# A change to a kernel

A Trainium2 kernel in Tile. Each change is traced through the code before it is run; then its result is given, and at the end why.

## The inputs

The reference program's inputs, by name, type and shape:

~~~text
L0_attn_x: float32 [16, 256, 256]
L0_attn_wq: float32 [256, 256]
L0_attn_wk: float32 [64, 256]
L0_attn_wv: float32 [64, 256]
L0_attn_wo: float32 [256, 256]
L0_ffn_Wr: float32 [8, 256]
L0_ffn_Wg: float32 [8, 256, 128]
L0_ffn_Wu: float32 [8, 256, 128]
L0_ffn_Wd: float32 [8, 128, 256]
L0_ffn_Wg_s: float32 [256, 128]
L0_ffn_Wu_s: float32 [256, 128]
L0_ffn_Wd_s: float32 [128, 256]
L1_attn_qkv_w: float32 [3072, 256]
L1_attn_g_w: float32 [2048, 256]
L1_attn_b_w: float32 [16, 256]
L1_attn_gk_w: float32 [16, 256]
L1_attn_conv_w: float32 [3072, 4]
L1_attn_out_norm_w: float32 [128]
L1_attn_o_w: float32 [256, 2048]
L1_ffn_lut: float32 [16]
L1_ffn_gate_idx: int32 [688, 256]
L1_ffn_up_idx: int32 [688, 256]
L1_ffn_down_idx: int32 [256, 688]
~~~

## The kernel

This version passes the check below. Parts that the changes do not touch are left out, as marked.

~~~python
from contextlib import ExitStack
from itertools import cycle
import numpy as np
import concourse.bass as bass
import concourse.tile as tile
from concourse import mybir
from concourse._compat import with_exitstack
F32 = mybir.dt.float32
I32 = mybir.dt.int32
U8 = mybir.dt.uint8
F16 = mybir.dt.float16
BF16 = mybir.dt.bfloat16
F32R = mybir.dt.float32r
AF = mybir.ActivationFunctionType
ALU = mybir.AluOpType
AX = mybir.AxisListType
PSUM = bass.MemoryType.PSUM
DRAM = bass.MemoryType.DRAM
P = 128
B, S, D = 16, 256, 256
NT = B * S // P
NSB = NT // 4
EPS = 1e-5
# ... lines 24 to 27 left out
G = H1 // KV1
LEVELS = (2, 4, 8, 16, 32)
XS = 2.0**12
SMALL = 2.0**-40
WS, NS, OS, HS = 2.0**13, 2.0**10, 20.0, 0.5
PS0_BUFS = {"s": 3, "m": 3, "e": 1, "y": 1}
PS0_ROLE = {"s": "s", "t": "s", "p": "m", "n": "s", "v": "m", "o": "m", "r": "s", "e": "e", "y": "y", "l": "m", "g": "m"}
PS_BUFS = {"pr": 2, "fr": 3, "bk": 3}
INTER1, NLUT = 688, 16
LOOKED_UP = (("gidx", INTER1, D), ("uidx", INTER1, D), ("didx", D, INTER1))
FC = [(i * P, min(P, INTER1 - i * P)) for i in range((INTER1 + P - 1) // P)]
def bcast(ap, axis, n):
    shape = list(ap.shape)
    shape.insert(axis, n)
    return ap.unsqueeze(axis).to_broadcast(shape)
def weave(*parts):
    turns = sorted((lo + (hi - lo) * (k + 0.5) / n, at, g) for at, (g, n, lo, hi) in enumerate((*x, 0, 1)[:4] if len(x) == 2 else x for x in parts) if g is not None for k in range(n))
    for _, _, g in turns:
        next(g, None)
@with_exitstack
def kernel_body(ctx: ExitStack, tc: tile.TileContext, a, out):
    nc = tc.nc
    PE, ACT, DVE, POOL = nc.tensor, nc.scalar, nc.vector, nc.gpsimd
    persist = ctx.enter_context(tc.tile_pool(name="persist", bufs=1))
    dram = ctx.enter_context(tc.tile_pool(name="scratch", bufs=1, space=DRAM))
    psum = None
    ident = persist.tile([P, P], F32, tag="ident", name="ident")
    nc.sync.dma_start(out=ident, in_=a["ident"])
    x = persist.tile([P, NT, D], F32, tag="x", name="x")
    def load_x(tiles):
        nc.sync.dma_start(
            out=x[:, tiles.start : tiles.stop, :],
            in_=a["x"][P * tiles.start : P * tiles.stop, :].rearrange("(n p) d -> p n d", p=P),
        )
    load_x(slice(0, 2))
    neghalf = persist.tile([P, 16], F32, tag="neghalf", name="neghalf")
    POOL.memset(neghalf, -0.5)
    def rsqrt_(t, n):
        POOL.tensor_tensor(t, t, neghalf[:, :n], ALU.pow)
    identh = persist.tile([P, P], F16, tag="identh", name="identh")
    DVE.tensor_copy(identh, ident)
    def normed(pool, name, tiles, xn, scale):
        n = len(tiles)
        st = pool.tile([P, 4, 6], F32, tag="ln_st", name=f"st_{name}", bufs=2)
        mv = pool.tile([P, 4, 2], F32, tag="ln_mv", name=f"mv_{name}", bufs=2)
        rs, shift = (pool.tile([P, 4], F32, tag=f"ln_{k}", name=f"{k}_{name}", bufs=2)[:, :n] for k in ("rs", "shift"))
# ... lines 74 to 83 left out
    def halve(pair, src):
        ACT.copy(pair[0], src)
        DVE.tensor_tensor(pair[1], src, pair[0].bitcast(F32) if pair[0].dtype == F32R else pair[0], ALU.subtract)
    def three(ps, l, r):
        todo = [(c, m, n) for c in range(2) for m, n in ((0, 0), (0, 1), (1, 0))]
        for k, (c, m, n) in enumerate(todo):
            PE.matmul(ps, lhsT=l[m][:, c], rhs=r[n][:, c], start=k == 0, stop=k == len(todo) - 1)
    def normed_pair(pool, tiles, tag, bufs, bank, dt=F32R, scale=1):
        n, nm = len(tiles), f"{tag}_{tiles[0]}"
        xn = pool.tile([P, n, D], F32, tag="ln_xn", name=f"xn_{nm}", bufs=1)
        normed(pool, nm, tiles, [xn[:, i] for i in range(n)], scale)
        pair = [pool.tile([P, 2, n * P], dt, tag=f"{tag}{m}", name=f"{tag}{m}_{nm}", bufs=bufs) for m in range(2)]
# ... lines 96 to 103 left out
    ones = persist.tile([P, P], F32, tag="ones", name="ones")
    POOL.memset(ones, 1.0)
    def greatest_of(p, bank, ts, name, sizes=()):
        n = len(ts)
        m = p.tile([P, n], F32, tag="mx", name=f"mx_{name}", bufs=2)
        for k, parts in enumerate(ts):
            mk = p.tile([P, len(parts)], F32, tag=f"mk{k}", name=f"mk_{name}_{k}", bufs=2)
# ... lines 111 to 119 left out
        mt = p.tile([n, 1], F32, tag="mt", name=f"mt_{name}", bufs=2)
        DVE.tensor_reduce(mt, pm[:n, :P], AX.X, ALU.max)
        diag = p.tile([n, n], F32, tag="diag", name=f"diag_{name}", bufs=2)
# ... lines 123 to 125 left out
        out = p.tile([P, n], F32, tag="most", name=f"most_{name}", bufs=2)
        DVE.tensor_scalar(out, pb[:, :n], 1e-12, None, ALU.max)
        return out
    def scales(p, most, name, bufs=2):
        n = most.shape[-1]
        up, down = (p.tile([P, n], F32, tag=f"{k}_{name[:2]}", name=f"{k}_{name}", bufs=bufs) for k in ("up", "down"))
        DVE.reciprocal(up, most)
        DVE.tensor_scalar(up, up, WS, None, ALU.mult)
        DVE.tensor_scalar(down, most, 1.0 / (WS * NS), None, ALU.mult)
        return up, down
    def split(pair, t, scale):
        ACT.activation(pair[0], t, AF.Copy, scale=scale)
        DVE.scalar_tensor_tensor(pair[1], t, scale, pair[0], ALU.mult, ALU.subtract)
    def ahead(stage, loads):
        left = [stage(*l) for l in loads[:1]]
        def take(use):
            left.extend(stage(*l) for l in loads[len(left) : len(left) + 1])
            take.at += 1
            return left[take.at - 1]
        take.at = 0
        return take
    def now(g):
        while True:
            try:
                next(g)
            except StopIteration as e:
                return e.value
    wl = {k: dram.tile([cols, rows], F32, tag=f"wl_{k}", name=f"wl_{k}") for k, rows, cols in LOOKED_UP}
    def lookups(pool, bank):
        R, L = P // NLUT, 688
        def small(n, shape, dt=F32):
            return pool.tile([P] + shape, dt, tag=f"lk_{n}", name=f"lk_{n}", bufs=1)
# ... lines 158 to 169 left out
        for name in wl:
            flat[name] = dram.tile([P, 2 * L], BF16, tag=f"ix_{name}", name=f"ix_{name}")
            src = a[name].rearrange("(p m) -> p m", p=P)
            for at in range(0, 2 * L, L):
                ix = pool.tile([P, L], I32, tag="lk_w", name=f"ix_{name}_{at}", bufs=1)
                xb = pool.tile([P, L], BF16, tag="lk_o", name=f"xb_{name}_{at}")
# ... lines 176 to 179 left out
        for name, rows, cols in LOOKED_UP:
            n = rows // R
            for c in range(0, cols, P):
                m = min(P, cols - c)
                src = flat[name].rearrange("p m -> (p m)")[c * rows : (c + m) * rows].rearrange("(r m) -> r m", r=R)
                w = pool.tile([P, L], F32, tag="lk_w", name=f"lk_w_{name}_{c}", bufs=1)[:m, :rows].rearrange("p (r n) -> p r n", r=R)
                step = L // m
                for k0 in range(0, n, step):
                    ks = min(step, n - k0)
                    xb = pool.tile([P, L], BF16, tag="lk_x", name=f"xr_{name}_{c}_{k0}")[:, : ks * m]
                    nc.sync.dma_start(out=xb, in_=bcast(src[:, k0 * m : (k0 + ks) * m], 0, NLUT))
                    hot = pool.tile([P, L], BF16, tag="lk_o", name=f"hot_{name}_{c}_{k0}")[:, : ks * m]
# ... lines 192 to 199 left out
    conv = persist.tile([P, 24, 4], F32, tag="conv", name="conv")
    onw, onw_size, most_conv = (persist.tile([P, 1], F32, tag=n, name=n) for n in ("onw", "onw_size", "most_conv"))
    beta = persist.tile([P, NT, H1], F32, tag="beta", name="beta")
    xd = [[dram.tile([P, 2, 512], F16, tag=f"xd{s}_{n}", name=f"xd{s}_{n}") for n in range(2)] for s in range(NSB)]
    al_d, dc_d = (dram.tile([NT, H1, P], F32, tag=n, name=n) for n in ("al_d", "dc_d"))
    ws = {}
    halves = lambda k, cols=slice(None): [a[k][c * P : (c + 1) * P, cols] for c in range(2)]
    def weights(j, p, one, stage, early=False):
        home = persist if j % 2 == 0 else p
        tile = lambda name, shape, dt=F32: home.tile([P] + shape, dt, tag=name, name=f"{name}_{j}", bufs=1)
        at_once = lambda name, srcs: [lambda use, n=n, src=src: stage(f"{name}_{use}_{n}", src) for n, src in enumerate(srcs)]
        wqkv = [tile(f"wqkv{n}", [2, (G + 2) * P], F16) for n in range(2)]
        blocks = [(slice(G * j * P, G * (j + 1) * P), slice(0, G * P))]
        blocks += [(slice(at * P, (at + 1) * P), slice(to * P, (to + 1) * P)) for at, to in ((H1 + j, G), (H1 + KV1 + j, G + 1))]
# ... lines 214 to 227 left out
        for n, (at, to, m) in enumerate(((G * j, 0, G), (H1 + j, G, 1), (H1 + KV1 + j, G + 1, 1))):
# ... lines 229 to 235 left out
        ws[j] = dict(wqkv=wqkv, cv=cv, sv=sv)
        wg = [tile(f"wga{n}", [2, G * P], F16) for n in range(2)]
        wo = [tile(f"woa{n}", [G, D], F16) for n in range(2)]
        parts = sources(f"g{j}", of_g)
        most = yield from greatest_of(p, one, [parts[:2], parts[2:]], f"g_{j}", [(1, onw_size)])
# ... lines 241 to 252 left out
    def gates(p, one):
# ... lines 254 to 256 left out
        st = p.tile([P, 2, 2 * H1], F32, tag="bgk", name="st_bgk", bufs=1)
# ... lines 258 to 261 left out
        bgk = [p.tile([P, 2, 2 * H1], F16, tag=f"bgk{n}", name=f"bgk{n}", bufs=1) for n in range(2)]
        split(bgk, st, up[:, 0:1])
        def of(bs):
            n, h = 2 * len(bs), 2 * len(bs) * H1
            nm = bs[0]
            xT = normed_pair(p, range(2 * nm, 2 * nm + n), "xT3", 1, one, F16, NS)
            for k, b in enumerate(bs):
                for d, t in zip(xd[b // 2], xT):
# ... lines 270 to 274 left out
            parts = p.tile([P, 512], F32, tag="e32", name=f"ga_{nm}", bufs=3)[:, : 8 * h].rearrange("p (k i n) -> p k i n", k=4, i=n)
# ... lines 276 to 287 left out
            gd = p.tile([P, 4 * H1], F32, tag="gd", name=f"gd_{nm}", bufs=1)[:, :h]
# ... lines 289 to 292 left out
            al, dc = p.tile([P, 512], F32, tag="e32", name=f"al_{nm}", bufs=3)[:h, : 2 * P].rearrange("p (n t) -> n p t", n=2)
# ... lines 294 to 300 left out
    def layer0(l0):
        wpool = l0.enter_context(tc.tile_pool(name="w0", bufs=1))
        p = l0.enter_context(tc.tile_pool(name="a", bufs=2))
        def bank(name, tag, dt=F32):
            return psum.tile([P, 512 if dt == F32 else 1024], dt, tag=PS0_ROLE[tag], name=name, bufs=PS0_BUFS[PS0_ROLE[tag]])
        def load(name, shape, src, queue=nc.scalar):
            t = wpool.tile(list(shape), F32, tag=name, name=f"w_{name}")
            queue.dma_start(out=t, in_=src)
            return t
        def load_pair(name, shape, srcs):
            pair = [wpool.tile([P] + list(shape), F32R, tag=f"{name}{m}", name=f"w_{name}{m}") for m in range(2)]
            for n, (at, src) in enumerate(srcs):
                hi, lo = (at(t) for t in pair)
                st = p.tile([P, 512], F32, tag="e32", name=f"st_{name}_{n}", bufs=3)
                st = st[:, : hi.shape[1] * hi.shape[2]].rearrange("p (c n) -> p c n", c=hi.shape[1])
                nc.sync.dma_start(out=st, in_=src)
                halve((hi, lo), st)
            return pair
# ... lines 319 to 323 left out
        for n in ("cmask", "cmaskT"):
            st = p.tile([P, P], F32, tag="t1", name=f"st_{n}", bufs=1)
            nc.sync.dma_start(out=st, in_=a[n])
            mb.append(wpool.tile([P, P], BF16, tag=n, name=f"w_{n}"))
            DVE.tensor_copy(mb[-1], st)
        identb = wpool.tile([P, P], BF16, tag="identb", name="identb")
        DVE.tensor_copy(identb, ident)
        Qt, Kt, V, qd, kd = [], [], [], [], []
        zero, one_ = (p.tile([P, S], BF16, tag=f"h{n}", name=k) for n, k in enumerate(("zero", "one")))
        POOL.memset(zero, 0.0)
        POOL.memset(one_, 1.0)
        for n in range(3):
            Qt.append(wpool.tile([P, 4, 4, 2, P], BF16, tag=f"Qt{n}", name=f"Qt{n}"))
            Kt.append(wpool.tile([P, 2, 4, S], BF16, tag=f"Kt{n}", name=f"Kt{n}"))
# ... lines 338 to 342 left out
            qd.append(dram.tile([51, 2, 16 * S], BF16, tag=f"qd{n}", name=f"qd{n}"))
            kd.append(dram.tile([6, 8, 2, 2, 4 * S], BF16, tag=f"kd{n}", name=f"kd{n}"))
            nc.sync.dma_start(out=qd[n][48:].rearrange("n f (h t) -> (n f h) t", t=S), in_=zero[:96])
        for n in range(4):
            V.append(wpool.tile([P, 2, KV0, 25], BF16, tag=f"V{n}", name=f"V{n}"))
            POOL.memset(V[n][:, :, :, 0:1], 1.0)
        def prepare(b):
# ... lines 350 to 353 left out
            t1 = p.tile([P, 3, S], F32, tag="t1", name=f"t1_{b}", bufs=1)
            both = p.tile([P, 9 * S // 2], F32, tag="both", name=f"both_{b}", bufs=1)
            t2 = both[:, : 3 * S].rearrange("p (n t) -> p n t", n=3)
            def two(k, n0):
                ps = bank(f"{k}_{b}", "p").rearrange("p (n t) -> p n t", n=2)
                for n in range(2):
                    three(ps[:, n], [t[:, :, (n0 + n) * P : (n0 + n + 1) * P] for t in wqkv], xT)
                return ps
# ... lines 362 to 367 left out
            kv = p.tile([P, S], F32, tag="kv", name=f"kv_{b}", bufs=1)
# ... lines 369 to 393 left out
            vf = p.tile([P, 2, KV0, 8], F32, tag="sums", name=f"vf_{b}", bufs=1)
# ... lines 395 to 401 left out
        def greatest(b):
# ... lines 403 to 409 left out
            nm = p.tile([P, 2, 32], F32, tag="nm", name=f"nm_{b}")
# ... lines 411 to 426 left out
            np_ = p.tile([P, 2, 3, 32], BF16, tag="np", name=f"np_{b}", bufs=1)
            rest = p.tile([P, 2, 32], F32, tag="nr", name=f"nr_{b}", bufs=1)
# ... lines 429 to 435 left out
            nt = p.tile([96, S], BF16, tag="nt", name=f"nt_{b}", bufs=1)
            DVE.tensor_copy(nt, pt[:96, :S])
            nd = dram.tile([96, S], BF16, tag="nd", name=f"nd_{b}", bufs=2)
# ... lines 439 to 443 left out
        def attention(b):
            qt, kt, v = Qt[b % 3], Kt[b % 3], V[b % 4]
            on = p.tile([P, 2, D], F32, tag="on", name=f"on_{b}", bufs=1)
            def weights(g):
                g2, half = g // 2, g % 2
                eh, el = [], []
                for n, (k, i) in enumerate(((0, 0), (0, 1), (1, 1))):
# ... lines 451 to 454 left out
                    e32 = p.tile([P, 4, P], F32, tag="e32", name=f"e32_{b}_{g}_{n}", bufs=3)
                    ACT.activation(e32, ps, AF.Exp, scale=SC0)
                    for name, es in (("eh", eh), ("el", el)):
                        es.append(p.tile([P, 4, P], F16, tag=name, name=f"{name}_{b}_{g}_{n}", bufs=5))
# ... lines 459 to 462 left out
            def values(g, eh, el, po):
# ... lines 464 to 471 left out
                sums = p.tile([P, 2, 8, 8], F32, tag="sums", name=f"sums_{b}_{g}", bufs=1)
# ... lines 473 to 488 left out
            oT = [p.tile([P, 2, S], F32R, tag=f"oT{m}", name=f"oT{m}_{b}", bufs=1) for m in range(2)]
# ... lines 490 to 501 left out
        def route(bs, xT):
# ... lines 503 to 505 left out
            lT = p.tile([P, 512], F32, tag="e32", name=f"lT_{b}", bufs=3)[:NE, :T]
# ... lines 507 to 511 left out
            def small(k, w=NE):
                return p.tile([P, 4, w], F32, tag=f"rt_{k}", name=f"rt_{k}_{b}", bufs=1)[:, :n]
# ... lines 514 to 541 left out
            cT = p.tile([P, 512], F32, tag="e32", name=f"cT_{b}", bufs=3)[:NE, :T]
            ACT.copy(cT, pc[:NE, :T])
            cd = dram.tile([NE, 2 * S], F32, tag="cd", name=f"cd_{b}", bufs=2)
# ... lines 545 to 547 left out
        def ready(bs):
            xT = normed_pair(p, range(2 * bs[0], 2 * bs[-1] + 2), "xT2", 2, lambda n: bank(n, "r"), F16, NS)
            yield
            cd = yield from route(bs, xT)
            for k, b in enumerate(bs):
                at = slice(k * S, (k + 1) * S)
                routed[b] = [t[:, :, at] for t in xT], cd[:, at]
            yield
        def experts(b):
# ... lines 557 to 560 left out
            def fetch(e):
                if e < NE:
                    cbs[e] = p.tile([P, S], F32, tag="cb", name=f"cb_{b}_{e}", bufs=3)
                    nc.sync.dma_start(out=cbs[e], in_=bcast(comb[e], 0, P))
            def up(e):
# ... lines 566 to 569 left out
                h = p.tile([P, S], F32, tag="h", name=f"h_{b}_{e}")
# ... lines 571 to 576 left out
                pair = [p.tile([P, S], F16, tag=f"h{m}", name=f"h{m}_{b}_{e}") for m in range(2)]
# ... lines 578 to 581 left out
            def down(e, pair):
                for i in range(2):
                    for k, (m, n) in enumerate(((0, 0), (0, 1), (1, 0))):
                        PE.matmul(
                            y[:, i], lhsT=pair[m][:, i * P : (i + 1) * P], rhs=wd[n][:, e, :],
                            start=e == order[0] and i == k == 0, stop=e == order[-1] and i == 1 and k == 2)
# ... lines 588 to 598 left out
        def pieces(name, rearr):
            return [(name, rearr(a[name][e : e + 2])) for e in range(0, NE, 2)] + [(name, rearr(a[f"{name}_s"].unsqueeze(0)))]
        def bring(name, src):
            t = p.tile([P, 512], F32, tag="st", name=f"st_{name}_{src.offset}")
            t = t[:, : src.shape[1] * src.shape[2]].rearrange("p (c n) -> p c n", c=src.shape[1])
            nc.sync.dma_start(out=t, in_=src)
            return t
# ... lines 606 to 608 left out
        half_down, y_down = (wpool.tile([P, 1], F32, tag=n, name=n) for n in ("half_down", "y_down"))
        experts_down = []
        def pair_of(name, shape):
            return [wpool.tile([P] + shape, F16, tag=f"{name}{m}", name=f"w_{name}{m}") for m in range(2)]
# ... lines 613 to 615 left out
            loads = [l for part in srcs for l in part] + [part[n] for n in order for part in srcs]
            take = ahead(bring, loads)
            most = yield from greatest_of(p, lambda n: bank(n, "r"), [[take] * len(part) for part in srcs] + [[lambda use: wr32]], "experts")
            up_, down = scales(wpool, most, "experts", 1)
            experts_down.append(down)
            DVE.tensor_scalar(half_down, down[:, 0:1], 0.5, None, ALU.mult)
            DVE.tensor_tensor(y_down, most[:, 0:1], most[:, 1:2], ALU.mult)
            DVE.scalar_tensor_tensor(y_down, y_down, 1.0 / (HS * WS), most[:, 2:3], ALU.mult, ALU.mult)
            split(wr, wr32, up_[:, 3:4])
            for n in order:
                for k, w in enumerate((wg, wu, wd)):
                    at = [t[:, 2 * n : min(2 * n + 2, NE + 1)] for t in w]
                    split(at if k == 2 else [t.rearrange("p e c n -> p (e c) n") for t in at], take("split"), up_[:, k : k + 1])
                    yield
        of = []
        def ready_gates():
            of.append((yield from gates(p, lambda n: bank(n, "g"))))
        def to_gates(bs):
            yield from of[0](bs)
        def stage(name, src):
            t = p.tile([P, 512], F32, tag="st", name=f"st_{name}")[:, : src.shape[-1]]
            nc.sync.dma_start(out=t, in_=src)
            return t
        STREAMS = ((prepare, 7, -3.4, -2.4), (greatest, 26, -1.7, -0.55), (attention, 34, 0, 0.9))
        TOGETHER = [(0,)] + [(b, b + 1) for b in range(1, B - 3, 2)] + [(b,) for b in range(B - 3, B)]
        READY, EXPERTS, GATES = (5, 1.15, 1.5), (28, 1.5, 2.4), (3, 3.3, 3.8)
        TAIL = {
            B - 4: ((1.15, 1.5), (1.5, 2.35), (3.2, 3.6)), B - 3: ((1.3, 1.6), (2.2, 2.95), (2.95, 3.2)),
            B - 2: ((1.25, 1.5), (1.95, 2.6), (2.6, 2.8)), B - 1: ((0.97, 1.15), (1.6, 2.2), (2.2, 2.4))}
        LOOK, LOAD, EXW, GTW = (120, 1, 16), (26, 5, 16), (31, -2.4, 1), (3, 1, 1.2)
        todo = [(make(b), n, b + lo, b + hi) for b in range(B) for make, n, lo, hi in STREAMS]
        for bs in TOGETHER:
            b, n = bs[-1], len(bs)
            (r0, r1), (e0, e1), (g0, g1) = TAIL[b] if b in TAIL else (READY[1:], EXPERTS[1:], GATES[1:])
            todo.append((ready(bs), READY[0], b + r0, b + r1))
            for k in range(n):
                at = b + e0 + k * (e1 - e0)
                todo.append((experts(bs[k]), EXPERTS[0], at, at + e1 - e0))
            todo.append((to_gates(bs), GATES[0], b + g0, b + g1))
        weave(*todo, (lookups(p, lambda n: bank(n, "l")), *LOOK), (weights(0, p, lambda n: bank(n, "g"), stage, True), *LOAD), (expert_weights(), *EXW), (ready_gates(), *GTW))
    def attention1(l1):
        gated_delta(tc, l1, a, x, ident, identh, ones, psum, (xd, al_d, dc_d, beta), ws, weights, rsqrt_)
    def ffn(l3):
        wpool = l3.enter_context(tc.tile_pool(name="w3", bufs=1))
        p = l3.enter_context(tc.tile_pool(name="c", bufs=2))
        NF, tags = len(FC), {"g": 2, "u": 2, "y": 2, "t": 2}
        def bank(name, tag):
            return psum.tile([P, 512], F32, tag=tag, name=name, bufs=tags[tag])
        def pairs(name, shape):
            return [wpool.tile([P] + shape, F32R, tag=f"{name}{m}", name=f"{name}{m}") for m in range(2)]
        wg1, wu1, wd1 = pairs("wg1", [2, NF * P]), pairs("wu1", [2, NF * P]), pairs("wd1", [NF, D])
        for pair, k in ((wg1, "gidx"), (wu1, "uidx")):
            for c in range(2):
                t = p.tile([P, NF * P], F32, tag="st", name=f"st_{k}_{c}")
                POOL.memset(t[:, INTER1:], 0.0)
                nc.sync.dma_start(out=t[:, :INTER1], in_=wl[k][c * P : (c + 1) * P, :])
                halve([w[:, c] for w in pair], t)
        t = p.tile([P, NF, D], F32, tag="std", name="std", bufs=1)
        POOL.memset(t[:, NF - 1, :], 0.0)
        for n, (r0, rows) in enumerate(FC):
            nc.sync.dma_start(out=t[:rows, n, :], in_=wl["didx"][r0 : r0 + rows, :])
        halve(wd1, t)
        def up(s, xT, h):
            for n in range(NF):
                pg, pu = bank(f"fg_{s}_{n}", "g"), bank(f"fu_{s}_{n}", "u")
                for ps, w in ((pg, wg1), (pu, wu1)):
                    three(ps, [t[:, :, n * P : (n + 1) * P] for t in w], xT)
                sg = p.tile([P, 512], F32, tag="sg1", name=f"sg1_{s}_{n}", bufs=3)
                ACT.activation(sg, pg, AF.Silu)
                DVE.tensor_tensor(sg, sg, pu, ALU.mult)
                ACT.copy(h[0][:, n, :], sg)
                POOL.tensor_tensor(h[1][:, n, :], sg, h[0][:, n, :].bitcast(F32), ALU.subtract)
                yield
        def down(s, h):
            y = p.tile([P, 4, D], F32, tag="y", name=f"y_{s}")
            for i2 in range(2):
                py = bank(f"fy_{s}_{i2}", "y").rearrange("p (i n) -> p i n", i=2)
                for i in range(2):
                    at = slice((2 * i2 + i) * P, (2 * i2 + i + 1) * P)
                    todo = [(n, m, o) for n in range(NF) for m, o in ((0, 0), (0, 1), (1, 0))]
                    for k, (n, m, o) in enumerate(todo):
                        PE.matmul(py[:, i, :], lhsT=h[m][:, n, at], rhs=wd1[o][:, n, :], start=k == 0, stop=k == len(todo) - 1)
                    if i == 0:
                        yield
                DVE.tensor_tensor(y[:, 2 * i2 : 2 * i2 + 2], x[:, 4 * s + 2 * i2 : 4 * s + 2 * i2 + 2, :], py, ALU.add)
                yield
            nc.sync.dma_start(out=out[512 * s : 512 * (s + 1), :].rearrange("(n p) d -> p n d", p=P), in_=y)
        ahead = lambda s: normed_pair(p, range(4 * s, 4 * s + 4), "xT4", 2, lambda n: bank(n, "t"))
        xT, last = ahead(0), None
        for s in range(NSB):
            now = xT
            h = [p.tile([P, NF, 512], F32R, tag=f"h{m}", name=f"h{m}_{s}") for m in range(2)]
            weave((up(s, now, h), NF), (last, 5))
            xT = ahead(s + 1) if s + 1 < NSB else None
            last = down(s, h)
        for _ in last:
            pass
    for phase in (layer0, attention1, ffn):
        with ExitStack() as stack:
            psum = stack.enter_context(tc.tile_pool(name=f"ps_{phase.__name__}", bufs=1, space=PSUM))
            phase(stack)
def gated_delta(tc, ctx, a, x, ident, identh, ones, psum, made, ws, weights, rsqrt_):
    nc = tc.nc
    PE, ACT, DVE, POOL = nc.tensor, nc.scalar, nc.vector, nc.gpsimd
    xd, al_d, dc_d, beta = made
    wp = ctx.enter_context(tc.tile_pool(name="w2", bufs=1))
    p = ctx.enter_context(tc.tile_pool(name="b", bufs=2))
    def bank(name, tag, dt=F32):
        return psum.tile([P, 512 if dt == F32 else 1024], dt, tag=tag, name=name, bufs=PS_BUFS[tag])
    one = lambda name: bank(name, "pr")
    def const(name, shape=(P, P), dt=F32):
        t = wp.tile(list(shape), dt, tag=name, name=f"c_{name}")
        nc.sync.dma_start(out=t, in_=a[name])
        return t
    nf = p.tile([P, 512], F32, tag="Tf", name="nf", bufs=2)[:, :P]
    nc.sync.dma_start(out=nf, in_=a["nbefore"])
    nbefore = wp.tile([P, P], F16, tag="nbefore", name="nbefore")
    DVE.tensor_copy(nbefore, nf)
    x0 = wp.tile([P, P, 2], F16, tag="x0", name="x0")
    for c in range(2):
        DVE.tensor_scalar(x0[:, :, c], ident, XS, None, ALU.mult)
    nident = wp.tile([P, P], F16, tag="nident", name="nident")
    DVE.tensor_scalar(nident, ident, -XS, None, ALU.mult)
    masks = p.tile([P, 512], F32, tag="Tf", name="masks", bufs=2)[:, :384].rearrange("p (n e) -> p n e", n=6)
    nc.sync.dma_start(out=masks, in_=a["blocks"])
    masks8 = wp.tile([P, 5, G, 64], U8, tag="masks8", name="masks8")
    DVE.tensor_copy(masks8, bcast(masks[:, 1:], 2, G))
    pairs = wp.tile([P, 64], F32, tag="pairs", name="pairs")
    DVE.scalar_tensor_tensor(pairs, ident.rearrange("p (e two) -> p e two", two=2)[:, :, 1], XS / SMALL, masks[:, 0], ALU.mult, ALU.add)
    odd = {s: masks8[:, n] for n, s in enumerate(LEVELS)}
    def three(ps, w, wcols, xs, xcols, flip=False):
        todo = [(c, m, n) for c in range(2) for m, n in ((0, 0), (0, 1), (1, 0))]
        for k, (c, m, n) in enumerate(todo):
            l, r = w[m][:, c, wcols], xs[n][:, c, xcols]
            PE.matmul(ps, lhsT=r if flip else l, rhs=l if flip else r, start=k == 0, stop=k == len(todo) - 1)
    def project(s, j, xT, w, r):
        nm = f"{s}_{j}"
        eq = p.tile([P, 4, G], F32, tag="eq", name=f"eq_{nm}", bufs=3)
        raw, tags = {}, cycle(("pr", "bk") if s == j == 0 else ("pr",))
        for n, ct in (("k", G), ("v", G + 1)) + tuple((h, h) for h in range(G)):
            ps = bank(f"pr_{nm}_{n}", next(tags))
            three(ps, w["wqkv"], slice(ct * P, (ct + 1) * P), xT, slice(0, 512))
            acc = p.tile([P, 512], F32, tag="acc", name=f"acc_{nm}_{n}", bufs=2)
            ACT.activation(acc, ps, AF.Copy, scale=w["cv"][:, ct, 3:4])
            to, frm = acc.rearrange("p (b t) -> p b t", b=2), ps.rearrange("p (b t) -> p b t", b=2)
            yield
            for d in (1, 2, 3):
                DVE.scalar_tensor_tensor(to[:, :, d:], frm[:, :, : S - d], w["cv"][:, ct, 3 - d : 4 - d], to[:, :, d:], ALU.mult, ALU.add)
                yield
            if n in ("k", "v"):
                raw[n] = dst = acc
            else:
                if n == 0:
                    q = p.tile([P, G, 512], F32, tag="q", name=f"q_{nm}")
                    r.update(q=q)
                dst = q[:, n, :]
            ACT.activation(dst, acc, AF.Silu)
            if n not in ("k", "v"):
                q2 = p.tile([P, 512], F32, tag="q2", name=f"q2_{nm}_{n}", bufs=1)
                ACT.activation(q2, dst, AF.Square)
            yield
            if n == "k":
                pk = bank(f"pk_{nm}", "pr").rearrange("p (i d) -> p i d", i=4)
                for i in range(4):
                    PE.transpose(pk[:, i, :], raw["k"][:, i * P : (i + 1) * P], ident)
                ss = p.tile([P, 4], F32, tag="kss", name=f"kss_{nm}")
                k2 = p.tile([P, P], F32, tag="sq", name=f"k2_{nm}", bufs=1)
                for i in range(4):
                    ACT.activation(k2, pk[:, i, :], AF.Square, accum_out=ss[:, i : i + 1])
                DVE.tensor_scalar(ss, ss, 1e-6, None, ALU.add)
                rsqrt_(ss, 4)
                k = p.tile([P, 4, P], F32, tag="k", name=f"k_{nm}")
                for i in range(4):
                    ACT.activation(k[:, i, :], pk[:, i, :], AF.Copy, scale=ss[:, i : i + 1])
                r.update(k=k)
                yield
            elif n != "v":
                pq = bank(f"pq_{nm}_{n}", "pr")[:, :4]
                for i in range(4):
                    PE.matmul(pq[:, i : i + 1], lhsT=q2[:, i * P : (i + 1) * P], rhs=ones[:, 0:1], start=True, stop=True)
                DVE.tensor_scalar(eq[:, :, n], pq, 1e-6, w["sv"][:, 1:2], ALU.add, ALU.mult)
                yield
            else:
                pv = bank(f"pv_{nm}", "pr")
                for i in range(4):
                    PE.transpose(pv[:, i * P : (i + 1) * P], raw["v"][:, i * P : (i + 1) * P], ident)
                v = p.tile([P, 4, P], F32, tag="v", name=f"v_{nm}", bufs=3)
                ACT.activation(v.rearrange("p i d -> p (i d)"), pv, AF.Copy, scale=w["sv"][:, 0:1])
                vh = p.tile([P, 2, P], F16, tag="vh", name=f"vh_{nm}", bufs=3)
                DVE.tensor_copy(vh, v.rearrange("p (b c) d -> p b c d", c=2)[:, :, 0, :])
                pt = bank(f"kn_{nm}", "pr")
                for i in range(4):
                    PE.transpose(pt[:, i * P : (i + 1) * P], r["k"][:, i, :], ident)
                kT = p.tile([P, 512], F32, tag="kT", name=f"kT_{nm}")
                ACT.copy(kT, pt)
                r.update(v=v, vh=vh, kT=kT)
                yield
        r.update(eq=eq)
        yield
    def decays(s, j, b, r):
        nm, hs = f"{s}_{j}_{b}", slice(G * j, G * j + G)
        Dm = [p.tile([P, G, P], F32, tag=f"Dm{c}", name=f"Dm{c}_{nm}", bufs=5 + c) for c in range(2)]
        for c in range(2):
            nc.sync.dma_start(out=Dm[c], in_=bcast(al_d[4 * s + 2 * b + c, hs, :], 0, P))
        yield
        for c in range(2):
            bI = p.tile([P, G, P], F32, tag="bI", name=f"bI_{nm}_{c}")
            POOL.tensor_tensor(bI, bcast(ident, 1, G), bcast(beta[:, 4 * s + 2 * b + c, hs], 2, P), ALU.mult)
            flat = lambda t: t.rearrange("p h t -> p (h t)")
            DVE.tensor_tensor_scan(flat(Dm[c]), flat(Dm[c]), flat(bI), 0.0, ALU.mult, ALU.add)
            yield
        end = p.tile([P, G], F32, tag="end", name=f"end_{nm}", bufs=5)
        DVE.tensor_copy(end, Dm[0][:, :, P - 1])
        r.update(A=Dm, end=end)
        yield
    def front(s, j, b, pr, r):
        nm, A = f"{s}_{j}_{b}", r["A"]
        XT = p.tile([P, G, P, 2], F16, tag="XT", name=f"XT_{nm}", bufs=4)
        even_cols = lambda t: t.bitcast(I32).rearrange("p (m two) -> p m two", two=2)[:, :, 0]
        POOL.tensor_copy(
            even_cols(XT.rearrange("p h t c -> p (h t c)")).rearrange("p (h n) -> p h n", h=G), bcast(even_cols(x0.rearrange("p t c -> p (t c)")), 1, G))
        cols = lambda c: slice((2 * b + c) * P, (2 * b + c + 1) * P)
        pk = bank(f"kk_{nm}", "fr")[:, : 2 * P].rearrange("p (c t) -> p c t", c=2)
        for c in range(2):
            PE.matmul(pk[:, c, :], lhsT=pr["kT"][:, cols(c)], rhs=pr["kT"][:, cols(c)], start=True, stop=True)
        kk = p.tile([P, 2, P], F32, tag="kk", name=f"kkm_{nm}", bufs=1)
        DVE.tensor_tensor(kk, pk, bcast(nbefore, 1, 2), ALU.mult)
        yield
        Th = [p.tile([P, G, P], F16, tag=f"Th{c}", name=f"Th{c}_{nm}", bufs=3 + c) for c in range(2)]
        Tl = [p.tile([P, G, P], F16, tag=f"Tl{c}", name=f"Tl{c}_{nm}", bufs=3 + c) for c in range(2)]
        for c in range(2):
            Tf = p.tile([P, 512], F32, tag="Tf", name=f"Tf_{nm}_{c}", bufs=2).rearrange("p (h t) -> p h t", h=G)
            POOL.tensor_tensor(Tf, A[c], bcast(kk[:, c, :], 1, G), ALU.mult)
            ACT.copy(Th[c], Tf)
            POOL.tensor_tensor(Tl[c], Tf, Th[c], ALU.subtract)
            yield
        for c in range(2):
            DVE.scalar_tensor_tensor(
                XT.rearrange("p h (n two) c -> p h n two c", two=2)[:, :, :, 1, c],
                Th[c].rearrange("p h (n two) -> p h n two", two=2)[:, :, :, 1], SMALL, bcast(pairs, 1, G), ALU.add, ALU.mult)
        X = p.tile([P, G, P, 2], F16, tag="X", name=f"X_{nm}")
        words = lambda t: t.rearrange("p h t c -> p (h t c)").bitcast(F32)
        DVE.transpose(words(X), words(XT))
        yield
        for s_ in LEVELS:
            even = lambda t: t.rearrange("p h (n two e) c -> p h n two e c", two=2, e=s_)[:, :, :, 0]
            py = bank(f"Y_{nm}_{s_}", "fr").rearrange("p (c h n) -> p c h n", c=2, h=G)
            pz = bank(f"Z_{nm}_{s_}", "fr").rearrange("p (c h n) -> p c h n", c=2, h=G)
            for c in range(2):
                for h in range(G):
                    PE.matmul(py[:, c, h, :], lhsT=Th[c][:, h, :], rhs=even(X)[:, h, :, :, c], start=True, stop=True)
            Y = p.tile([P, 2, G, 64], F16, tag="Y", name=f"Y_{nm}_{s_}")
            ACT.activation(Y, py, AF.Copy, scale=XS**-2)
            yield
            for c in range(2):
                for h in range(G):
                    PE.matmul(pz[:, c, h, :], lhsT=XT[:, h, :, c], rhs=Y[:, c, h, :], start=True, stop=True)
            DVE.copy_predicated(
                X.rearrange("p h (n two e) c -> p (h n) two e c", two=2, e=s_)[:, :, 0],
                bcast(odd[s_].rearrange("p h (n e) -> p (h n) e", e=s_), 3, 2), pz.rearrange("p c h (n e) -> p (h n) e c", e=s_),
            )
            yield
            if s_ < 32:
                DVE.transpose(words(XT), words(X))
            yield
        dB = p.tile([P, G, P], F32, tag="dB", name=f"dB_{nm}", bufs=1)
        nc.scalar.dma_start(out=dB, in_=bcast(dc_d[4 * s + 2 * b + 1, G * j : G * j + G, :], 0, P))
        r.update(Th=Th, Tl=Tl, dB=dB)
        px = bank(f"XT_{nm}", "fr", F16).rearrange("p (c h t) -> p c h t", c=2, h=G)
        py = bank(f"Y_{nm}_64", "fr").rearrange("p (c h n) -> p c h n", c=2, h=G)
        for c in range(2):
            for h in range(G):
                PE.matmul(py[:, c, h, :], lhsT=Th[c][:, h, :], rhs=X[:, h, 0:64, c], start=True, stop=True)
        Y = p.tile([P, 2, G, 64], F16, tag="Y", name=f"Y_{nm}_64")
        ACT.activation(Y, py, AF.Copy, scale=XS**-2)
        for c in range(2):
            for h in range(G):
                PE.transpose(px[:, c, h, :], X[:, h, :, c], identh)
        XF = XT.rearrange("p h t c -> p (h t c)").rearrange("p (c h t) -> p c h t", c=2, h=G)
        ACT.copy(XF, px)
        yield
        pz = bank(f"Z_{nm}_64", "fr").rearrange("p (c h n) -> p c h n", c=2, h=G)
        for c in range(2):
            for h in range(G):
                PE.matmul(pz[:64, c, h, :], lhsT=Y[:, c, h, :], rhs=XF[:, c, h, 64:P], start=True, stop=True)
        ACT.copy(XF[:64, :, :, 64:P], pz[:64])
        yield
        for c in range(2):
            pa = bank(f"qk_{nm}_{c}", "fr").rearrange("p (h t) -> p h t", h=G)
            PE.matmul(pa, lhsT=pr["kT"][:, cols(c)], rhs=pr["q"][:, :, cols(c)], start=True, stop=True)
            DVE.tensor_tensor(A[c], A[c], pa, ALU.mult)
            yield
        r.update(XF=XF)
    def back(s, j, b, pr, xT, w, r):
        nm = f"{s}_{j}_{b}"
        A, XF, Th, Tl, v = r["A"], r["XF"], r["Th"], r["Tl"], pr["v"]
        def ps(n):
            return bank(f"{n}_{nm}", "bk").rearrange("p (h d) -> p h d", h=G)
        def half(n, dt=F32, bufs=1):
            return p.tile([P, G, P], dt, tag=n, name=f"{n}_{nm}", bufs=bufs)
        def per_head(fn):
            for h in range(G):
                fn(h)
        def gate(h2):
            pg = bank(f"g_{nm}_{h2}", "pr").rearrange("p (h t) -> p h t", h=2)
            for h in (h2, h2 + 1):
                three(pg[:, h - h2, :], w["wg"], slice(h * P, (h + 1) * P), xT, slice(b * S, (b + 1) * S))
            ACT.activation(sg[:, h2 : h2 + 2, :], pg, AF.Silu, scale=w["gdown"][:, 0:1])
        def solve(c, rh, rf):
            z0 = ps(f"z0{c}")
            per_head(lambda h: PE.matmul(z0[:, h, :], lhsT=XF[:, c, h, :], rhs=rh(h), start=True, stop=True))
            zh = half(f"zh{c}", F16)
            ACT.activation(zh, z0, AF.Copy, scale=1.0 / XS)
            yield
            pp = ps(f"pp{c}")
            PE.matmul(pp, lhsT=nident, rhs=zh, start=True, stop=False)
            for m in (Th[c], Tl[c]):
                per_head(lambda h: PE.matmul(pp[:, h, :], lhsT=m[:, h, :], rhs=zh[:, h, :], start=False, stop=m is Tl[c] and h == G - 1))
            res = half("res", F16, 2)
            DVE.scalar_tensor_tensor(res, pp, 1.0 / XS, rf, ALU.mult, ALU.add)
            yield
            dz = ps(f"dz{c}")
            per_head(lambda h: PE.matmul(dz[:, h, :], lhsT=XF[:, c, h, :], rhs=res[:, h, :], start=True, stop=True))
            z = half("z")
            DVE.scalar_tensor_tensor(z, dz, 1.0 / XS, zh, ALU.mult, ALU.add)
            yield
            return z
        f = p.tile([P, 2, G], F32, tag="f", name=f"f_{nm}")
        sq = p.tile([P, P], F32, tag="sq", name=f"sq_{nm}", bufs=1)
        def finish(c, o):
            per_head(lambda h: ACT.activation(sq, o[:, h, :], AF.Square, accum_out=f[:, c, h : h + 1]))
            DVE.scalar_tensor_tensor(f[:, c], f[:, c], 1.0 / DK, pr["eq"][:, 2 * b + c, :], ALU.mult, ALU.add)
            rsqrt_(f[:, c], G)
            O = half("O")
            per_head(lambda h: ACT.activation(O[:, h, :], o[:, h, :], AF.Copy, scale=f[:, c, h : h + 1]))
            yield
            return O
        def gated(c, O):
            pt = ps(f"ot{c}")
            per_head(lambda h: PE.transpose(pt[:, h, :], O[:, h, :], ident))
            tc_ = slice(c * P, (c + 1) * P)
            DVE.scalar_tensor_tensor(sg[:, :, tc_], pt, w["out"][:, 0:1], sg[:, :, tc_], ALU.mult, ALU.mult)
            pair = half("gh", F16), half("gl", F16)
            ACT.copy(pair[0], sg[:, :, tc_])
            POOL.tensor_tensor(pair[1], sg[:, :, tc_], pair[0], ALU.subtract)
            return pair
        def add(c, pair):
            py = bank(f"y_{nm}_{c}", "bk")[:, :D]
            todo = [(h, m, n) for h in range(G) for m, n in ((0, 0), (0, 1), (1, 0))]
            for k, (h, m, n) in enumerate(todo):
                PE.matmul(py, lhsT=pair[m][:, h, :], rhs=w["wo"][n][:, h, :], start=k == 0, stop=k == len(todo) - 1)
            xb = x[:, 4 * s + 2 * b + c, :]
            return DVE.scalar_tensor_tensor(xb, py, w["out"][:, 1:2], xb, ALU.mult, ALU.add)
        kb, kd, qd = half("kb"), half("kd"), half("qd", bufs=2)
        now = slice((2 * b + 1) * P, (2 * b + 2) * P)
        POOL.tensor_tensor(kb, bcast(pr["k"][:, 2 * b, :], 1, G), bcast(r["end"], 2, P), ALU.mult)
        POOL.tensor_tensor(kd, bcast(pr["kT"][:, now], 1, G), r["dB"], ALU.mult)
        POOL.tensor_tensor(qd, pr["q"][:, :, now], r["dB"], ALU.mult)
        z0 = yield from solve(0, lambda h: pr["vh"][:, b, :], bcast(v[:, 2 * b, :], 1, G))
        st = ps("st")
        per_head(lambda h: PE.matmul(st[:, h, :], lhsT=kb[:, h, :], rhs=z0[:, h, :], start=True, stop=True))
        S0 = half("S0")
        ACT.copy(S0, st)
        yield
        o0 = ps("o0")
        per_head(lambda h: PE.matmul(o0[:, h, :], lhsT=A[0][:, h, :], rhs=z0[:, h, :], start=True, stop=True))
        yield
        ks = ps("ks")
        per_head(lambda h: PE.matmul(ks[:, h, :], lhsT=kd[:, h, :], rhs=S0[:, h, :], start=True, stop=True))
        R, Rh = half("R"), half("Rh", F16)
        DVE.tensor_tensor(R, bcast(v[:, 2 * b + 1, :], 1, G), ks, ALU.subtract)
        ACT.copy(Rh, R)
        yield
        O0 = yield from finish(0, o0)
        sg = p.tile([P, G, S], F32, tag="sg", name=f"sg_{nm}", bufs=1)
        gate(0)
        yield
        z1 = yield from solve(1, lambda h: Rh[:, h, :], R)
        gate(2)
        yield
        o1 = ps("o1")
        for h in range(G):
            PE.matmul(o1[:, h, :], lhsT=qd[:, h, :], rhs=S0[:, h, :], start=True, stop=False)
            PE.matmul(o1[:, h, :], lhsT=A[1][:, h, :], rhs=z1[:, h, :], start=False, stop=True)
        yield
        pair = gated(0, O0)
        yield
        O1 = yield from finish(1, o1)
        add(0, pair)
        yield
        pair = gated(1, O1)
        yield
        r["last"] = add(1, pair)
        yield
    steps = [(s, j) for j in range(KV1) for s in range(NSB)]
    units = [(n, b) for n in range(len(steps)) for b in range(2)]
    xTs, prs, rs = {}, {}, {}
    def stage(name, src):
        t = p.tile([P, 512], F32, tag="Tf", name=f"st_{name}", bufs=2)[:, : src.shape[-1]]
        nc.sync.dma_start(out=t, in_=src)
        return t
    def projected(n):
        s, j = steps[n]
        xTs[n] = [p.tile([P, 2, 512], F16, tag=f"xT3{m}", name=f"xT3{m}_{s}_{j}", bufs=3) for m in range(2)]
        for d, t in zip(xd[s], xTs[n]):
            nc.sync.dma_start(out=t, in_=d)
        prs[n] = {}
        yield from project(s, j, xTs[n], ws[j], prs[n])
    def unit(make, *more):
        def of(i):
            n, b = units[i]
            s, j = steps[n]
            yield from make(s, j, b, *[m[n] for m in more], *([ws[j]] if make is back else []), rs.setdefault(i, {}))
        return of
    PROJECT, WEIGHTS = (37, -3.03, -1.03), (26, -13, -6)
    STREAMS1 = ((unit(decays), 4, -2.3, -2.08), (unit(front, prs), 24, -2.07, -0.33), (unit(back, prs, xTs), 18, 0.1, 1.78))
    at = lambda i, lo, hi: (i + lo, i + hi)
    weave(
        *((weights(j, p, one, stage), WEIGHTS[0], *at(2 * NSB * j, *WEIGHTS[1:])) for j in range(1, KV1)),
        *((projected(n), PROJECT[0], *at(2 * n, *PROJECT[1:])) for n in range(len(steps))),
        *((make(i), n, *at(i, *t)) for i in range(len(units)) for make, n, *t in STREAMS1))
def _constants():
    t = np.arange(S, dtype=np.float32)
    inv = (1.0 / np.float32(10000.0) ** (np.arange(0, HD0, 2, dtype=np.float32) / np.float32(HD0))).astype(np.float32)
    ang = np.outer(t, inv).astype(np.float32).astype(np.float64)
    turns = [np.repeat(ang.T, 32, axis=0), np.tile(np.repeat(ang.T, 16, axis=0), (2, 1))]
    (cos, sin), (cosk, sink) = ([g(t).astype(np.float32) for g in (np.cos, np.sin)] for t in turns)
    sink[: P // 2] *= -1
    p, f = np.arange(P)[:, None], np.arange(P)[None, :]
    c = {
        "ident": (p == f).astype(np.float32),
        "cos": cos,
        "sin": sin, "cosk": cosk, "sink": sink,
        "cmask": np.where(f <= p, 0.0, -1e30).astype(np.float32),
        "cmaskT": np.where(p <= f, 0.0, -1e30).astype(np.float32),
        "value": np.repeat(np.arange(NLUT), P // NLUT).astype(np.float32)[:, None],
        "rows8": np.tile(np.eye(P // NLUT), (NLUT, 1)).astype(np.float32),
        "iota8": np.arange(NE, 0, -1).astype(np.float32),
        "nbefore": np.where(p < f, -XS, 0.0).astype(np.float32),
    }
    e = np.arange(64)[None, :]
    c["blocks"] = np.stack([p == 2 * e] + [p // s == 2 * (e // s) + 1 for s in LEVELS], axis=1).astype(np.float32)
    return c
def _laid_out(i):
    f = lambda k: np.asarray(i[k])
    wq, wk, wv = f("L0_attn_wq"), f("L0_attn_wk"), f("L0_attn_wv")
    q = wq.reshape(4, 2, 4, 4, 2, D).transpose(4, 3, 1, 0, 2, 5).reshape(2 * P, D)
    k = wk.reshape(4, 2, 4, 2, D).transpose(3, 2, 1, 0, 4)
    side = lambda k: np.concatenate([k.reshape(8, 8, D), wv.reshape(8, 8, D)], axis=1).reshape(P, D)
    wqkv = np.concatenate([q, side(k), side(k[::-1])], axis=0)
    blocks = lambda t: np.concatenate([t[:, c : c + P].ravel() for c in range(0, t.shape[1], P)])
    d = {
        "x": f("L0_attn_x").reshape(B * S, D),
        "wqkvT": wqkv.T,
        "woT": f("L0_attn_wo").T,
        "wrT": f("L0_ffn_Wr").T,
        "wg": f("L0_ffn_Wg"), "wu": f("L0_ffn_Wu"), "wd": f("L0_ffn_Wd"),
        "wg_s": f("L0_ffn_Wg_s"), "wu_s": f("L0_ffn_Wu_s"), "wd_s": f("L0_ffn_Wd_s"),
        "qkvT": f("L1_attn_qkv_w").T,
        "gT": f("L1_attn_g_w").T,
        "bgkT": np.concatenate([f("L1_attn_b_w"), f("L1_attn_gk_w")], axis=0).T,
        "conv": f("L1_attn_conv_w"),
        "onw": f("L1_attn_out_norm_w"),
        "oT": f("L1_attn_o_w").T,
        "lut": f("L1_ffn_lut"),
        "gidx": blocks(f("L1_ffn_gate_idx")), "uidx": blocks(f("L1_ffn_up_idx")), "didx": blocks(f("L1_ffn_down_idx")),
    }
    d.update(_constants())
    return {k: np.ascontiguousarray(v) for k, v in d.items()}
def build(arrays):
    import concourse.bacc as bacc
    nc = bacc.Bacc("TRN2", target_bir_lowering=False, num_devices=1)
    aps = {
        k: nc.dram_tensor(f"in_{k}", v.shape, mybir.dt.from_np(v.dtype), kind="ExternalInput").ap() for k, v in arrays.items()
    }
    out = nc.dram_tensor("out_0", (B * S, D), F32, kind="ExternalOutput").ap()
    with tile.TileContext(nc, schedule_with_timeline_sim=True) as tc:
        kernel_body(tc, aps, out)
    return nc
def kernel(**inputs):
    from concourse.bass_utils import run_bass_kernel_spmd
    arrays = _laid_out(inputs)
    nc = build(arrays)
    r = run_bass_kernel_spmd(nc, [{f"in_{k}": v for k, v in arrays.items()}], core_ids=[0])
    return r.results[0]["out_0"].reshape(B, S, D)
~~~

## The check

Each version is built for the chip and then run in the instruction-level simulator with its race detector on. The run must end, and the outputs must be finite and agree with the reference within bounds. A version can fail by a data race, a semaphore race, a deadlock, NaN or inf, wrong values, a read of memory that it has not written, or a refusal by the build. The simulator fills memory that was never written with NaN and refuses most reads of bytes that still belong to an earlier tile. Tile gives a tile its slot at its first write; tiles of one tag take their slots in the order in which the code first writes them, while other ready work may be reordered; a deadlock over slots is found when the kernel is built.

## Change 1, to the kernel above

~~~diff
--- before.py
+++ after.py
@@ -1016,7 +1016,7 @@
         return t
     def projected(n):
         s, j = steps[n]
-        xTs[n] = [p.tile([P, 2, 512], F16, tag=f"xT3{m}", name=f"xT3{m}_{s}_{j}", bufs=3) for m in range(2)]
+        xTs[n] = [p.tile([P, 2, 512], F16, tag=f"xT3{m}", name=f"xT3{m}_{s}_{j}", bufs=2) for m in range(2)]
         for d, t in zip(xd[s], xTs[n]):
             nc.sync.dma_start(out=t, in_=d)
         prs[n] = {}
~~~

### Trace

1. The diff has one hunk. In `projected(n)` of `gated_delta`, the pair `xTs[n]` (tags `xT30` and `xT31`, shape [P, 2, 512] F16, pool `b`) goes from `bufs=3` to `bufs=2`. Shape, indices, PSUM tags and the DMA are the same. SBUF use falls by 2 x 2 KiB per partition, so space is no concern.

2. Writers and readers of a pair. The writer is `nc.sync.dma_start(out=t, in_=d)` in `projected(n)`. The readers are the projections, `three(ps, w["wqkv"], slice(ct * P, (ct + 1) * P), xT, slice(0, 512))`, and then `gate(0)` and `gate(2)` inside `back`, through `three(pg[:, h - h2, :], w["wg"], ..., xT, slice(b * S, (b + 1) * S))`. `back` receives `xTs[n]` for both units of step n, i = 2n and i = 2n+1. A pair therefore lives until `gate(2)` of unit 2n+1.

3. Positions in the code order follow from `weave`, which sorts turns by lo + (hi - lo)(k + 0.5)/count. For `projected(n)` they are 2n - 3.03 + 2(k + 0.5)/37, so turn 0 falls at 2n - 3.003. For `back` of unit i they are i + 0.1 + 1.68(k + 0.5)/18 = i + 0.147 + 0.0933k.

4. Turns in `back`: three in `solve(0)` (k = 0 to 2), `st`/`S0` (3), `o0` (4), `ks` (5), `finish(0)` (6), `gate(0)` (7), `solve(1)` (8 to 10), `gate(2)` (11). The gates of unit i thus fall at i + 0.80 and i + 1.17.

5. First trips. `projected(0)` starts at -3.00 and takes slot 0; `projected(1)` starts at -1.00 and takes slot 1. `projected(2)` starts at 0.997. With two slots its pair needs the slot of step 0. Is step 0 finished by then? Unit 0's `gate(0)` is at 0.80, but its `gate(2)` is at 1.17, and unit 1's gates are at 1.80 and 2.17. Three of the four gate calls come later in the code.

6. Does a late release only cost time? The DMA for step 2 must wait for every access of step 0's pair, and those gates could be scheduled ahead of it if nothing else held them. The PSUM tag has to be examined for that.

7. Turn 0 of `projected(2)` also runs `ps = bank(f"pr_{nm}_{n}", next(tags))` and `three`. Here `cycle(("pr", "bk") if s == j == 0 else ("pr",))` gives `pr`, since `steps[2]` is s = 2, j = 0. So `pr_2_0_k` is written at 0.997 in the code, before `bank(f"g_{nm}_{h2}", "pr")` of unit 0's `gate(2)` at 1.17. Tiles of one tag get their first writes in code order, so the gate's tile cannot be written before `pr_2_0_k`. Having two `pr` banks does not alter that order.

8. The chain closes. The first matmul of `pr_2_0_k` reads step 2's pair; that pair's DMA needs step 0's slot; the slot is released only after the matmuls of `g_0_0_0_2` and of unit 1's gates; those write `pr` tiles queued behind `pr_2_0_k`. No reordering of other ready work breaks the chain, because each link is a data dependence, a slot release or same-tag order.

9. A middle trip: `projected(n+2)` begins at 2n + 0.997, while step n's last gate is at 2n + 2.17. For n = 3 that is 6.997 against 8.17, the same inversion. For the last step there is no successor and so no demand, but the first occurrence is already at n = 0. NSB = 32/4 = 8, so at least eight steps exist whatever `KV1` is.

10. Comparison with three slots: `projected(n+3)` begins at 2n + 2.997, after 2n + 2.17, so every reader of the reused slot precedes it in the code. This agrees with the earlier version passing.

11. Could another printed allocation use these tags and shift the slots? Layer 0's `xT3` uses belong to pool `a`, another pool. The body of `weights` is partly left out; its printed tags are `wqkv`, `wga` and `woa`. Nothing printed adds or frees an `xT30` slot.

12. Weighing: the slot cycle is certain, since it rests on fixed `weave` positions. Stale data or a race is not the expected form, since the release waits for all accessors of the old tile. The forecast is a deadlock over slots, found when the kernel is built, at the write of step 2's `xT3` pair.

Verdict before the run: it deadlocks (chance of passing: 3 in 100).

### Result

The version deadlocked.

~~~text
DeadlockException: Deadlock detected!
Tile xT30_2_0_20641 (needed by I-20643, InstDMACopy from kernel.py::1021) is waiting for a slot of tag 'xT30' of pool 'b' (bufs=2); all of that tag's slots are held by xT30_0_0_19734, xT30_1_0_20025.
Tile xT31_2_0_20642 (needed by I-20644, InstDMACopy from kernel.py::1021) is waiting for a slot of tag 'xT31' of pool 'b' (bufs=2); all of that tag's slots are held by xT31_0_0_19735, xT31_1_0_20026.
Tile dB_1_0_1_21253 (needed by I-21254, InstDMACopy from kernel.py::882) is waiting for a slot of tag 'dB' of pool 'b' (bufs=1); all of that tag's slots are held by dB_1_0_0_20809.
Tile kd_1_0_0_21147 (needed by I-21150, InstTensorTensor from kernel.py::972) is waiting for a slot of tag 'kd' of pool 'b' (bufs=1); all of that tag's slots are held by kd_0_0_1_20692.
Tile XT_2_0_1_21507 (needed by I-21508, InstTensorCopy from kernel.py::835) is waiting for a slot of tag 'XT' of pool 'b' (bufs=4); all of that tag's slots are held by XT_0_0_1_20009, XT_1_0_0_20279, XT_1_0_1_20613, XT_2_0_0_21072.
Tile Dm1_3_0_1_22344 (needed by I-22346, InstDMACopy from kernel.py::819) is waiting for a slot of tag 'Dm1' of pool 'b' (bufs=6); all of that tag's slots are held by Dm1_0_0_1_19966, Dm1_1_0_0_20234, Dm1_1_0_1_20548, Dm1_2_0_0_20991, Dm1_2_0_1_21428, Dm1_3_0_0_21898.
Tile kb_1_0_1_21592 (needed by I-21595, InstTensorTensor from kernel.py::971) is waiting for a slot of tag 'kb' of pool 'b' (bufs=1); all of that tag's slots are held by kb_1_0_0_21146.
Tile Dm0_3_0_1_22343 (needed by I-22345, InstDMACopy from kernel.py::819) is waiting for a slot of tag 'Dm0' of pool 'b' (bufs=5); all of that tag's slots are held by Dm0_1_0_0_20233, Dm0_1_0_1_20547, Dm0_2_0_0_20990, Dm0_2_0_1_21427, Dm0_3_0_0_21897.
Tile bI_4_0_0_0_22860 (needed by I-22861, InstTensorTensor from kernel.py::823) is waiting for a slot of tag 'bI' of pool 'b' (bufs=2); all of that tag's slots are held by bI_3_0_1_0_22391, bI_3_0_1_1_22413.
[cut]
~~~

## Trying a fix

Steps 5 to 8 found it: `xT30_2_0_20641` and `xT31_2_0_20642` find both slots held by steps 0 and 1. The printed message is cut. A repair can free each pair after projection; retiming `PROJECT` would push it past `front`. Small gate-only copies from `xd[s]` suffice.

~~~diff
--- before.py
+++ after.py
@@ -920,5 +920,5 @@
             pg = bank(f"g_{nm}_{h2}", "pr").rearrange("p (h t) -> p h t", h=2)
             for h in (h2, h2 + 1):
-                three(pg[:, h - h2, :], w["wg"], slice(h * P, (h + 1) * P), xT, slice(b * S, (b + 1) * S))
+                three(pg[:, h - h2, :], w["wg"], slice(h * P, (h + 1) * P), gx, slice(0, S))
             ACT.activation(sg[:, h2 : h2 + 2, :], pg, AF.Silu, scale=w["gdown"][:, 0:1])
         def solve(c, rh, rf):
@@ -989,4 +989,7 @@
         O0 = yield from finish(0, o0)
         sg = p.tile([P, G, S], F32, tag="sg", name=f"sg_{nm}", bufs=1)
+        gx = [p.tile([P, 2, S], F16, tag=f"xTg{m}", name=f"xTg{m}_{nm}", bufs=1) for m in range(2)]
+        for d, t in zip(xd[s], gx):
+            nc.sync.dma_start(out=t, in_=d[:, :, b * S : (b + 1) * S])
         gate(0)
         yield
~~~

The pair's last reader becomes the projection, over by 2n - 1.03, before reuse at 2n + 0.997. The new tags need one slot each: unit i + 1 loads at i + 1.80, after unit i's `gate(2)` at i + 1.17. They take 2 KiB per partition against the 4 KiB saved. No yield is added, so the turns stay as they were. The remaining risk is a fault hidden by the deadlock, which seems slight. Chance of passing: 93 in 100.

The patched version passed the check.

The patched version passed with `bufs=2` for the shared pair, so moving the gates' reads to `gx` cures the fault for the check; it was not run on a chip. It gives up 2 of the 4 KiB saved and fetches the gates' input from `xd[s]` again. With one slot per `xTg` tag, a load waits for the preceding unit's gates. `back` still receives `xT`, now unused. One slot per `xTg` tag is shown sufficient here only.

## Why change 1 failed

The stated rule that tiles of one tag are first written in code order decides the case. Under tag `pr` it puts the first projection tile of step 2 ahead of gate tiles whose matmuls must finish before step 0's pair is released. Before the change, the third slot protected these lines: the first reuse of step 0's slot fell to `projected(3)` at 2.997, after the last gate at 2.17.

On a chip. The build stops while the instructions are being ordered, so no program exists and nothing reaches a chip.

The trace in hindsight. The forecast was right. Steps 7 and 8 decided it, and they hold: they joined the `xT3` slot wait to the order of tag `pr`. The result settles step 12's forecast of a build-time deadlock at step 2's pair, with the holders that step 5 named. The `pr` link is not named in the printed message and rests on the code; the patched version's pass agrees with it, since there the gates no longer read the pair. Step 11 rested partly on the left-out body of `weights`; the listed holders of `xT30` and `xT31` include no foreign tile.

To carry over. When a change lowers `bufs` of a tile shared between woven generators, compute the position of the turn that first reuses the slot and of the old tile's last reader. If the reuse comes first, look for a way in which that reader waits on the blocked work. It may be a second tag, such as `pr` here, on which the blocked work, or work that needs its result, takes a tile ahead of the reader or of work that the reader needs. It may also be a data dependence of the reader on the blocked work.
